# A change to a kernel

A Trainium2 kernel in raw Bass. Each change is traced through the code before it is run; then its result is given, and at the end why.

## The inputs

The reference program's inputs, by name, type and shape:

~~~text
L0_attn_hidden_states: float32 [1, 1024, 512]
L0_attn_up_w: float32 [128, 512]
L0_attn_gate_w: float32 [128, 512]
L0_attn_local_point: float32 [128]
L0_attn_local_approx_output: float32 [512, 128]
L0_attn_fuse_weight: float32 [512, 128, 6]
L0_attn_discount_factor: float32 [6]
L0_attn_ffn_gate_w: float32 [1248, 512]
L0_attn_ffn_up_w: float32 [1248, 512]
L0_attn_ffn_down_w: float32 [512, 1248]
L0_ffn_router_w: float32 [8, 512]
L0_ffn_router_b: float32 [8]
L0_ffn_A: float32 [8, 16, 512]
L0_ffn_Bm: float32 [8, 512, 16]
L1_attn_Wq: float32 [512, 512]
L1_attn_bq: float32 [512]
L1_attn_Wk: float32 [512, 512]
L1_attn_bk: float32 [512]
L1_attn_Wv: float32 [512, 512]
L1_attn_bv: float32 [512]
L1_attn_Wo: float32 [512, 512]
L1_attn_bo: float32 [512]
L1_ffn_base_W: float32 [512, 512]
L1_ffn_base_b: float32 [512]
L1_ffn_router_W: float32 [15, 512]
L1_ffn_router_b: float32 [15]
L1_ffn_A: float32 [8, 16, 512]
L1_ffn_B: float32 [8, 512, 16]
L1_ffn_expert_map: int32 [15]
~~~

## The kernel

This version passes the check below. Parts that the changes do not touch are left out, as marked.

~~~python
from contextlib import ExitStack
import numpy as np
import concourse.bass as bass
from concourse import mybir
F32 = mybir.dt.float32
F32R = mybir.dt.float32r
BF16 = mybir.dt.bfloat16
I32 = mybir.dt.int32
ALU = mybir.AluOpType
ACT = mybir.ActivationFunctionType
AX = mybir.AxisListType
P = 128
TOK, D = 1024, 512
KD = D // P
NT = TOK // P
HALF = TOK // 2
HT = HALF // P
FF = 1248
FC = -(-FF // P)
FSHORT = FF - (FC - 1) * P
ORDERS = 6
ORDER_MIN = 4
DELTA_MAX = 2.5
NE = 8
RANK = 16
SCALE0 = 8.0 / RANK
SCALE1 = 32.0 / 16.0
ROUTES = 2 * NE - 1
ROUTES_PAD = 16
HEADS, HD = 32, 16
GH = 4
GROUPS = HEADS // GH
QK_ROWS = 3 * HD
SIDE = 64
ST_ROWS = QK_ROWS + 2
DEN_COLS = GH * HALF // P
STACKS = 4
HEAD_ORDER = (0, 2, 1, 3)
EPS = 1e-5
MASKED = -1.0e30
SLOT = 1024
RESIDENT = ["lora_a", "lora_b"]
# ... lines 43 to 45 left out
RES_AT = {name: n for n, name in enumerate(RESIDENT)}
def weight_items():
    items, arrays = [], []
    def add(dest, name):
        if name not in arrays:
            arrays.append(name)
        items.append((dest, name))
    for half in range(2):
# ... lines 54 to 70 left out
ITEMS, ARRAYS = weight_items()
def lay_out_weights(w):
    def kxm(a):
        t = a.T
        return t.reshape(t.shape[0] // P, P, t.shape[1]).transpose(1, 0, 2)
# ... lines 76 to 79 left out
    at = {name: n for n, name in enumerate(ARRAYS)}
    def put(name, n, a):
        if a.ndim == 3:
            a = a.reshape(P, -1)
        out[at[name], :a.shape[0], n:n + a.shape[1]] = a
    def pair(name, left, right):
        v = out[at[name]].reshape(P, KD, 2, P)
        v[:, :, 0, :left.shape[2]] = left
        v[:, :, 1, :right.shape[2]] = right
# ... lines 89 to 122 left out
VEC_POINT, VEC_ROUTER0, VEC_ROUTER1, VEC_Q, VEC_K, VEC_V = 0, 1, 2, 3, 3 + KD, 3 + 2 * KD
VECS = VEC_V + KD
QSTEPS = [(0, j) for j in range(HT)] + [(1, j) for j in (0, 5, 1, 6, 2, 7, 3, 4)]
STEPS = len(QSTEPS)
DIAGONAL = [s for s, (half, j) in enumerate(QSTEPS) if j >= HT * half]
LAG = 2
NPROB = GH * (LAG + 1)
# ... lines 130 to 136 left out
MAX_UNITS = max_units()
UNITS = len(MAX_UNITS)
UNIT_COST = 128
MAX_START = 4
MAX_END = 3
VECTOR_COLUMNS = 400
SPLIT_AT = {(0, 0): "wo0", (0, 1): "wo1"}
INVERT_AT = (HT + LAG + 2, LAG + 3)
DIVIDE_AT = {(g, s): (g // 2 - 1, half) for g in range(2, GROUPS, 2) for half, s in ((0, 1), (1, 9))}
DIVIDE_AT[GROUPS - 1, STEPS - 2] = (KD - 1, 0)
OUT_PARTS = [(t, k) for t in range(HT) for k in range(KD - 1)]
OUT_AT = {}
for _n, (_t, _k) in enumerate(OUT_PARTS):
    OUT_AT.setdefault((GROUPS - 2, MAX_END + 3 + _n // 2), []).append((_t, _k))
    OUT_AT.setdefault((GROUPS - 1, 2 + _n * (STEPS - 2) // len(OUT_PARTS)), []).append((HT + _t, _k))
X_AFTER = (3, 4)
def step_width(s):
    half, j = QSTEPS[s]
    return HALF - max(0, P * j - HALF * half)
def per_bank(s):
    return 2 if step_width(s) <= 2 * P else 1
def score_bank(s, place):
    hh = HEAD_ORDER[place]
    return (place, 0) if per_bank(s) == 1 else (hh // 2, hh % 2)
def banks_before(g, s):
    per_group = [GH // per_bank(n) for n in range(STEPS)]
    return g * sum(per_group) + sum(per_group[:s])
RING = 3
WIDE_RING = RING + 2
WIDE_FROM = banks_before(GROUPS - 2, MAX_END + 1)
assert WIDE_FROM % RING == 0
def score_place(b):
    return b % RING if b < WIDE_FROM else (b - WIDE_FROM) % WIDE_RING
# ... lines 170 to 189 left out
MAX_PLAN = max_plan()
def extras(g, s, hh):
    todo = list(MAX_PLAN.get((g, s, hh), []))
    if 1 <= g < GROUPS - 1 and (s, hh) == (MAX_END + 2, 0):
        todo.append(("m", g + 1, 0))
    if hh == GH - 1:
        todo += [("o", t, k) for t, k in OUT_AT.get((g, s), [])]
    return todo
def psum_users():
    users = [("x", 0), ("x", 1)]
    for half in range(2):
        users += [("s", half), ("f", half * FC), ("l", half)]
        for c in range(1, FC):
            users.append(("f", half * FC + c))
            if c in X_AFTER:
                users.append(("x", 2 + 2 * half + X_AFTER.index(c)))
    users += [("r", 0)] + [(which, m) for m in range(2) for which in ("q", "k")]
    users += [("a", 0), ("w", 0)]
    for g in range(2):
        users += [("max", UNITS * g + u) for u in range(UNITS)] + [("q", 2 + g), ("m", g), ("k", 2 + g)]
    users += [(kind, k) for g in range(GROUPS) for s in range(STEPS) for hh in range(GH)
              for kind, k, part in extras(g, s, hh) if kind != "o" or part == 0]
    users = [(user, (2 * (n % 2), 2 * (n % 2) + 1)) for n, user in enumerate(users)]
    return users + [(("last", n), (2 * n, 2 * n + 1)) for n in range(2)]
USERS = psum_users()
USER_AT = {u: n for n, (u, _) in enumerate(USERS)}
def build(nc, stream, router1, x_in, vec, bias_rows, discount, expert_map, heads_dram, den_dram, out):
    nodes = ExitStack()
    with nodes:
        def sem(name):
            return nodes.enter_context(nc.semaphore(name))
        def sb(stack, name, shape, dt=F32):
            return stack.enter_context(nc.sbuf_tensor(name, shape, dt))
        ident = sb(nodes, "ident", [P, P])
# ... lines 224 to 235 left out
        vec_sb = sb(nodes, "vec_sb", [P, VECS])
# ... lines 237 to 272 left out
        block1 = ExitStack()
# ... lines 274 to 276 left out
        attn_hi = sb(block1, "attn_hi", [P, KD, TOK], F32R)
        attn_lo = sb(block1, "attn_lo", [P, KD, TOK], F32R)
        v_sb = sb(block1, "v_sb", [P, NT, HEADS // 2, 3 * HD])
        probs = sb(block1, "probs", [P, NPROB, HALF])
        u_sb = sb(block1, "u_sb", [P, 2, HALF])
        hw1 = [sb(block1, f"hw1_{n}", [P, TOK], F32R) for n in ("hi", "lo")]
        den = sb(block1, "den", [P, 2, DEN_COLS])
        u_all, den_all = stage[:, 0, :], stage[:, 1, :]
        maxcol = sb(block1, "maxcol", [P, 2, GH, NT])
        maxrest = sb(block1, "maxrest", [P, 2, GH, NT // 2])
        negm = sb(block1, "negm", [GH * NT, 2, 2, P], F32R)
# ... lines 288 to 295 left out
        slot = [nodes.enter_context(nc.psum_tensor(f"slot{n}", [P, 2, 512], F32)) for n in range(2)]
        bank = [nodes.enter_context(nc.psum_tensor(f"bank{n}", [P, 512], F32)) for n in range(4)]
        S = {name: sem(name) for name in (
# ... lines 299 to 307 left out
            "max_ready max_free max_joined m_ready m_free "
            "q_stored k_stored stacks0 stacks1 stacks2 stacks3 negm_landed0 negm_landed1 "
            "st_ready exp_done masked pv_done u_free u_landed0 u_landed1 "
            "den_landed0 den_landed1 den_inverted den_stored den_spread0 den_spread1 last_den last_f last_hi last_lo "
            "attn_f attn_hi_ready attn_lo_ready y_biased y_added o_ready o_free last_ready out_sb_ready stored dve k_ones blank "
        ).split()}
        def queries(g):
            if g % STACKS == STACKS - 1:
                return xt_hi[:, KD - 2:, :]
            return qst[:, g % STACKS]
        def keys(g):
            if g % STACKS == STACKS - 1:
                return xt_lo[:, KD - 2:, :]
            return kst[:, g % STACKS]
        def head_rows(hh, rows):
            side = hh // 2
            return slice(SIDE * side, SIDE * side + rows)
        def wide(ap, *dims):
            return bass.AP(ap.tensor, ap.offset, [ap.ap[0], *[list(d) for d in dims]])
        def slot_of(user):
            return slot[USERS[USER_AT[user]][1][0] // 2]
        def bank_of(user):
            n = USERS[USER_AT[user]][1][0]
            return slot[n // 2][:, n % 2, :]
        def freed(user):
            n = USER_AT[user]
            waits = []
            for b in USERS[n][1]:
                before = [u for u, at in USERS[:n] if b in at]
                if before:
                    kind, k = before[-1]
                    waits.append((S["t_lo"], 7 * k + 1) if kind == "s" else (S[f"{kind}_free"], k + 1))
            return waits[:1] if len(set(str(w) for w in waits)) == 1 else waits
        def h_done(k):
            half, c = k // FC, k % FC
            return (S["out_ready"], HT * (half + 1)) if c == FC - 1 else (S["h_used"], (FC - 1) * half + c + 1)
        def x_bank(q, n):
            return slot_of(("x", q))[:, n, :] if q < 6 else bank[2 * (q - 6) + n][:, :]
        def o_bank(t):
            return slot_of(("last", t // 2))[:, t % 2, :] if t < 4 else bank[t - 4][:, :]
        def score_ps(b):
            n = score_place(b)
            return bank[n][:, :] if n < RING else slot[n - RING][:, 1, :]
        def wait_slot(pe, user):
            for f in freed(user):
                pe.wait_ge(*f)
        item_at, ring_at = {}, {}
# ... lines 355 to 358 left out
        def ring_of(name, half=0):
            n = item_at[(name, half)]
            r = ring_at[n] % 2
            return n, ring_hi[:, r, :], ring_lo[:, r, :]
# ... lines 363 to 384 left out
        def res(name):
            return res_hi[:, RES_AT[name], :], res_lo[:, RES_AT[name], :]
# ... lines 387 to 389 left out
        def natural(which, m, part):
            if m % 2:
                return (attn_hi, attn_lo)[part][:, 2 + "qk".index(which), :]
            return (qst, kst)["qk".index(which)][:, 2, part, :]
        block = nodes.enter_context(nc.Block())
        @block.sync
        def _(sp):
            def weights(n):
                if n >= 2:
                    sp.wait_ge(S["w_lo"], n - 1)
                sp.dma_start(stage[:, n % 2, :], stream[ARRAYS.index(ITEMS[n][1])]).then_inc(S[f"w_landed{n % 2}"], 16)
# ... lines 401 to 441 left out
            def neg_max(g):
                sp.wait_ge(S["m_free"], g + 1)
                for side in range(2):
                    for part in range(2):
                        row = queries(g)[SIDE * side + QK_ROWS + part:SIDE * side + QK_ROWS + part + 1].bitcast(F32)
                        columns = negm[2 * NT * side:2 * NT * (side + 1), g % 2, part, :].bitcast(F32)
                        sp.dma_start(row.rearrange("p b (i n) -> p (b i) n", n=P), columns
                                     ).then_inc(S[f"negm_landed{g % 2}"], 16)
            def gather(g, half):
                e = 2 * g + half
                columns = slice(half * HALF, (half + 1) * HALF)
                rows = [HD * (GH * (g % 2) + hh) for hh in range(GH)]
                u_at = [32 * hh + HD * (hh % 2) for hh in range(GH)]
                den_at = [32 * hh + HD * ((hh + 1) % 2) for hh in range(GH)]
                sp.wait_ge(S["u_free"], e + 1)
                if e == 0:
                    sp.wait_ge(S["w_lo"], len(ITEMS))
                if g % 2 == 0 and g > 0:
                    sp.wait_ge(S["attn_lo_ready"], 2 * (g // 2 - 1) + half + 1)
                for hh in range(GH):
                    if e == 2 * GROUPS - 1:
                        sp.dma_start(den_all[rows[hh]:rows[hh] + HD, columns], u_sb[den_at[hh]:den_at[hh] + HD, half, :]
                                     ).then_inc(S["last_den"], 16)
                    else:
                        sp.dma_start(den[P // GH * hh:P // GH * (hh + 1), half, :],
                                     u_sb[den_at[hh]:den_at[hh] + 1, half, :].rearrange("p (c n) -> p c n", n=DEN_COLS)
                                     ).then_inc(S[f"den_landed{half}"], 16)
                if e == 2 * GROUPS - 1:
                    return
                for hh in range(GH):
                    sp.dma_start(u_all[rows[hh]:rows[hh] + HD, columns], u_sb[u_at[hh]:u_at[hh] + HD, half, :]
                                 ).then_inc(S[f"u_landed{half}"], 16)
            def spread_den(g, half):
                e = 2 * g + half
                sp.wait_ge(S["den_inverted"], e + 1)
                sp.dma_start(den_dram[e].rearrange("h (c n) -> (h c) n", n=DEN_COLS), den[:, half, :]
                             ).then_inc(S["den_stored"], 16)
                sp.wait_ge(S["den_stored"], 16 * (e + 1))
                to = (slice(GH * HD * (g % 2), GH * HD * (g % 2 + 1)), slice(half * HALF, (half + 1) * HALF))
                sp.dma_start(den_all[to], bass.AP(den_dram.tensor, den_dram[e, 0].offset,
                                                  [[HALF, GH], [0, HD], [1, HALF]])
                             ).then_inc(S[f"den_spread{half}"], 16)
            store("q", 0)
            store("k", 0)
# ... lines 486 to 501 left out
            for g in range(GROUPS):
                for s in range(STEPS):
# ... lines 504 to 508 left out
                        neg_max(g + 1)
                    if s == INVERT_AT[1] + 1 and g > 0:
                        spread_den(g - 1, 1)
                    if s == HT + LAG:
                        gather(g, 0)
                    if s == INVERT_AT[0] + 1:
                        spread_den(g, 0)
            def store_out(t):
                sp.wait_ge(S["out_sb_ready"], t + 1)
                sp.dma_start(out[t], x_sb[:, t, :]).then_inc(S["stored"], 16)
            gather(GROUPS - 1, 1)
            for t in range(NT):
                store_out(t)
            sp.wait_ge(S["stored"], 16 * NT)
        @block.gpsimd
        def _(pool):
            pool.memset(ident[:], 0.0).then_inc(S["ident_ready"], 1)
            pool.wait_ge(S["ident_ready"], 1)
            pool.affine_select(out=ident[:], in_=ident[:], compare_op=ALU.not_equal, fill=1.0, base=0,
                               pattern=[[-1, P]], channel_multiplier=1).then_inc(S["ident_ready"], 1)
            pool.memset(eps_col[:], EPS).then_inc(S["const_ready"], 1)
            pool.memset(prob[:], -1.0).then_inc(S["const_ready"], 1)
            pool.memset(late_row[:].rearrange("p a n -> p (a n)"), 0.0).then_inc(S["const_ready"], 1)
            pool.memset(late_key[:].rearrange("p a n -> p (a n)"), 0.0).then_inc(S["const_ready"], 1)
            pool.dma_start(vec_sb[:], vec).then_inc(S["vec_landed"], 16)
            pool.dma_start(disc[:], discount.partition_broadcast(P)).then_inc(S["vec_landed"], 16)
            pool.dma_start(map_i[:], expert_map.partition_broadcast(P)).then_inc(S["vec_landed"], 16)
            pool.dma_start(rw_stage[:], router1).then_inc(S["vec_landed"], 16)
            for part in range(2):
                rows = slice(SIDE * part, SIDE * part + SIDE)
                pool.wait_ge(S["const_ready"], 4 + 2 * part)
                pool.affine_select(out=late_row[rows], in_=late_row[rows], compare_op=ALU.not_equal, fill=1.0,
                                   base=0, pattern=[[SIDE, 2], [-1, P]], channel_multiplier=1
                                   ).then_inc(S["const_ready"], 1)
                pool.affine_select(out=late_key[rows], in_=late_key[rows], compare_op=ALU.is_ge, fill=MASKED,
                                   base=0, pattern=[[SIDE, 2], [-1, P]], channel_multiplier=1
                                   ).then_inc(S["const_ready"], 1)
            pool.wait_ge(S["const_ready"], 8)
            pool.iota(expert_id[:], pattern=[[1, NE]], base=0, channel_multiplier=0,
                      allow_small_or_imprecise_dtypes=True).then_inc(S["const_ready"], 1)
            pool.wait_ge(S["out_free"], 8)
            for n, row in enumerate((base_bc, bo_bc)):
                pool.dma_start(row, bias_rows[n].partition_broadcast(P)).then_inc(S["bias_landed"], 16)
            pool.memset(v_sb[:, :, :, HD:2 * HD].rearrange("p t h d -> p (t h) d"), 1.0).then_inc(S["k_ones"], 1)
            pool.wait_ge(S["xn_ready"], 2 * NT)
            for g in range(2):
                pool.memset(keys(g).rearrange("p b n -> p (b n)").bitcast(F32), 1.0).then_inc(S["blank"], 1)
            pool.wait_ge(S["bias_landed"], 32)
            pool.tensor_tensor(bo_bc, bo_bc, base_bc, ALU.add).then_inc(S["k_ones"], 1)
            pool.wait_ge(S["k_ones"], 2)
            for t in range(NT):
                pool.wait_ge(S["v_done"], t + 1)
                pool.tensor_tensor(x_sb[:, t, :], x_sb[:, t, :], bo_bc, ALU.add).then_inc(S["y_biased"], 1)
            for t in range(NT):
                pool.wait_ge(S["y_free"], t + 1)
                pool.wait_ge(S["y_biased"], t + 1)
                pool.tensor_tensor(x_sb[:, t, :], x_sb[:, t, :], y_sb[t % 2], ALU.add).then_inc(S["y_added"], 1)
            for g in range(GROUPS):
                for s, (half, j) in enumerate(QSTEPS):
                    if s in DIAGONAL:
                        b = GH * (STEPS * g + s) % NPROB
                        pool.wait_ge(S["exp_done"], banks_before(g, s + 1))
                        part = probs[:, b:b + GH, 0:P]
                        pool.affine_select(out=part, in_=part, compare_op=ALU.is_ge, fill=0.0, base=0,
                                           pattern=[[0, GH], [1, P]], channel_multiplier=-1
                                           ).then_inc(S["masked"], 1)
        @block.scalar
        def _(act):
            def split_hi(n):
                dest, name = ITEMS[n]
                act.wait_ge(S[f"w_landed{n % 2}"], 16 * (n // 2 + 1))
                if dest == "ring" and ring_at[n] >= 2:
                    act.wait_ge(*ring_done(ring_at[n] - 2))
                if dest == "v0":
                    act.wait_ge(S["out_free"], 8)
                if dest == "base0":
                    act.wait_ge(S["q_stored"], 32 * 2)
                    act.wait_ge(S["k_stored"], 32 * 2)
                if dest == "wo0":
                    act.wait_ge(S["k_ready"], KD)
                act.activation(destination(n)[0], stage[:, n % 2, :], ACT.Copy).then_inc(S["w_hi"], 1)
# ... lines 590 to 676 left out
            def project_hi(which, m):
                bias = vec_sb[:, VEC_Q + m:VEC_Q + m + 1] if which == "q" else vec_sb[:, VEC_K + m:VEC_K + m + 1]
                act.wait_ge(S[f"{which}_ready"], m + 1)
                if m >= 2:
                    act.wait_ge(S[f"{which}_stored"], 32 * (m - 1))
                if m == 3:
                    act.wait_ge(S["y_done"], NT)
                act.activation(natural(which, m, 0), slot_of((which, m))[:].rearrange("p a n -> p (a n)"), ACT.Identity,
                               bias=bias).then_inc(S[f"{which}_hi"], 1)
            def take_u(g, half):
                e = 2 * g + half
                act.wait_ge(S["pv_done"], STEPS * g + HT + NT * half)
                if g >= 1:
                    act.wait_ge(S[f"u_landed{half}"], 64 * g)
                    act.wait_ge(S[f"den_landed{half}"], 64 * g)
                act.activation(u_sb[:, e % 2, :], bank[3][:], ACT.Copy).then_inc(S["u_free"], 1)
            def attn_split_hi(m, half):
                k = 2 * m + half
                act.wait_ge(S["attn_f"], k + 1)
                if k == 0:
                    act.wait_ge(S["y_done"], NT)
                if m == 2:
                    act.wait_ge(S["q_stored"], 32 * KD)
                    act.wait_ge(S["k_stored"], 32 * KD)
                at = slice(half * HALF, (half + 1) * HALF)
                act.activation(attn_hi[:, m, at], u_all[:, at], ACT.Identity, bias=vec_sb[:, VEC_V + m:VEC_V + m + 1]
                               ).then_inc(S["attn_hi_ready"], 1)
            project_hi("q", 0)
            act.wait_ge(S["logit_ready"], 3)
            act.activation(prob[:, :, 0:ROUTES], logit[:, :, 0:ROUTES], ACT.Exp).then_inc(S["exp_ready"], 1)
# ... lines 707 to 734 left out
            for g in range(GROUPS):
                for s, (half, j) in enumerate(QSTEPS):
# ... lines 737 to 741 left out
                    if STEPS * g + s > LAG:
                        act.wait_ge(S["pv_done"], STEPS * g + s - LAG)
                    elif s == LAG:
                        act.wait_ge(S["y_added"], NT)
                    for place in range(GH // heads):
# ... lines 747 to 750 left out
                        act.activation(probs[:, to:to + heads, 0:n],
                                       score_ps(b)[:, 0:heads * n].rearrange("p (h n) -> p h n", n=n),
                                       ACT.Exp, scale=HD ** -0.5).then_inc(S["exp_done"], 1)
                    if (g, s - 1) in DIVIDE_AT:
                        attn_split_hi(*DIVIDE_AT[g, s - 1])
                    if (g, s) in SPLIT_AT:
                        split_hi(item_at[(SPLIT_AT[g, s], 0)])
            take_u(GROUPS - 1, 1)
            act.wait_ge(S["u_free"], 2 * GROUPS)
            for hh in range(GH):
                row, at = HD * (GH * ((GROUPS - 1) % 2) + hh), 32 * hh + HD * (hh % 2)
                act.dma_start(u_all[row:row + HD, HALF:], u_sb[at:at + HD, 1, :]).then_inc(S["u_landed1"], 16)
            for t in range(HT, NT):
                at = slice(t * P, (t + 1) * P)
                act.wait_ge(S["last_f"], t - HT + 1)
                act.activation(attn_hi[:, KD - 1, at], u_all[:, at], ACT.Identity,
                               bias=vec_sb[:, VEC_V + KD - 1:VEC_V + KD]).then_inc(S["last_hi"], 1)
        @block.tensor
        def _(pe):
            def product(out_ap, a, b, start, stop):
                pe.matmul(out_ap, a[0], b[0], start=start, stop=False)
                pe.matmul(out_ap, a[0], b[1], start=False, stop=False)
                return pe.matmul(out_ap, a[1], b[0], start=False, stop=stop)
# ... lines 774 to 791 left out
            def weight(name, half=0):
                n, hi, lo = ring_of(name, half)
                pe.wait_ge(S["w_lo"], n + 1)
                return tuple(t.rearrange("p (k m) -> p k m", k=KD) for t in (hi, lo))
# ... lines 796 to 824 left out
                def res_item(name):
                    return item_at[(f"res{RES_AT[name] // 2}", 0)]
# ... lines 827 to 874 left out
            def route_logits(n):
                return from_xt(slot_of(("r", 0))[0:ROUTES_PAD, n, :], (rw_hi, rw_lo), 0, ROUTES_PAD, n * HALF, HALF)
# ... lines 877 to 901 left out
            def maxima(u):
                g = u // UNITS
                i, slots, c, n = MAX_UNITS[u % UNITS]
                wait_slot(pe, ("max", u))
                if u % UNITS == 0:
                    pe.wait_ge(S[f"stacks{g % STACKS}"], 128 * (g // STACKS + 1) + 32 * (g % STACKS >= 2))
                    if g == 0:
                        pe.wait_ge(S["const_ready"], 8)
                diagonal = c + n == (i + 1) * P
                ps = slot_of(("max", u))
                for k, sl in enumerate(slots):
                    for side in range(2):
                        rows = slice(SIDE * side, SIDE * side + QK_ROWS)
                        last = pe.matmul(ps[:, side, k * n:(k + 1) * n], queries(g)[rows, sl, i * P:(i + 1) * P],
                                         keys(g)[rows, sl, c:c + n], start=(k == 0),
                                         stop=(k == len(slots) - 1 and not diagonal), skip_group_check=True)
                if diagonal:
                    for part in range(2):
                        for side in range(2):
                            rows = slice(SIDE * side, SIDE * side + SIDE)
                            for k in range(len(slots)):
                                last = pe.matmul(ps[:, side, (k + 1) * n - P:(k + 1) * n], late_row[rows, part, :],
                                                 late_key[rows, part, :], start=False,
                                                 stop=(part == 1 and k == len(slots) - 1), skip_group_check=True)
                last.then_inc(S["max_ready"], 1)
            def turn_maxima(g):
                pe.wait_ge(S["max_joined"], g + 1)
                wait_slot(pe, ("m", g))
                pe.transpose(slot_of(("m", g))[0:GH * NT, 0, 0:P],
                             maxcol[:, g % 2].rearrange("p h i -> p (h i)"), ident[:]).then_inc(S["m_ready"], 1)
# ... lines 932 to 994 left out
            def weigh_values(k):
                g, s = k // STEPS, k % STEPS
                half, j = QSTEPS[s]
                c0 = max(0, P * j - HALF * half)
                pe.wait_ge(S["exp_done"], banks_before(g, s + 1))
                if s in DIAGONAL:
                    pe.wait_ge(S["masked"], NT * g + DIAGONAL.index(s) + 1)
                if j == 0 and 2 * g + half > 0:
                    pe.wait_ge(S["u_free"], 2 * g + half)
                stop = s in (HT - 1, STEPS - 1)
                for hh in range(GH):
                    last = pe.matmul(bank[3][32 * hh:32 * hh + 2 * HD, c0:HALF], v_sb[:, j, (GH * g + hh) // 2, HD * (hh % 2):HD * (hh % 2 + 2)],
                                     probs[:, (GH * k + hh) % NPROB, 0:HALF - c0], start=(j == 0), stop=stop)
                last.then_inc(S["pv_done"], 1)
                return last
            def out_project(ps, t, k, start, stop):
                return product(ps, tuple(x[:, k, t * P:(t + 1) * P] for x in (attn_hi, attn_lo)),
                               tuple(x[:, k, :] for x in wo_w), start, stop)
            for g in range(GROUPS):
                for s in range(STEPS):
                    for hh in range(GH):
                        score(g, s, hh)
                        for kind, u, part in extras(g, s, hh):
                            if kind == "max":
                                maxima(u)
                            elif kind == "m":
                                turn_maxima(u)
                            elif kind == "o":
                                if part == 0:
                                    pe.wait_ge(S["w_lo"], len(ITEMS))
                                    pe.wait_ge(S["attn_lo_ready"], 2 * (KD - 2) + 1 + u // HT)
                                    wait_slot(pe, ("o", u))
                                last = out_project(slot_of(("o", u))[:, 0, :], u, part, part == 0, part == KD - 2)
# ... lines 1028 to 1032 left out
            for k in range(STEPS * GROUPS - LAG, STEPS * GROUPS):
                weigh_values(k)
            pe.wait_ge(S["attn_lo_ready"], 2 * KD - 1)
            pe.wait_ge(S["o_free"], NT)
            for t in range(HT):
                out_project(o_bank(t), t, KD - 1, True, True).then_inc(S["last_ready"], 1)
            pe.wait_ge(S["exp_done"], banks_before(GROUPS, 0))
            pe.wait_ge(S["u_free"], 2 * GROUPS)
            for t in range(HT, NT):
                pe.wait_ge(S["last_lo"], t - HT + 1)
                out_project(o_bank(t), t, KD - 1, True, True).then_inc(S["last_ready"], 1)
        @block.vector
        def _(dve):
            chain = [0]
            def then(ins):
                chain[0] += 1
                ins.then_inc(S["dve"], 1)
                dve.wait_ge(S["dve"], chain[0])
            def split_lo(n):
                dve.wait_ge(S["w_hi"], n + 1)
                hi, lo = destination(n)
                dve.tensor_tensor(lo, stage[:, n % 2, :], hi.bitcast(F32), ALU.subtract).then_inc(S["w_lo"], 1)
            def statistics(q):
                t0 = 2 * (q % 4)
# ... lines 1057 to 1066 left out
            def invert_std(q):
                t0 = 2 * (q % 4)
                dve.wait_ge(S["std_ready"], q + 1)
                then(dve.reciprocal(rstd[:, t0:t0 + 2], rstd[:, t0:t0 + 2]))
# ... lines 1071 to 1151 left out
            def take_out(t):
                dve.wait_ge(S["out_ready"], t + 1)
                dve.tensor_tensor(x_sb[:, t, :], bank[t % HT][:, :], x_sb[:, t, :], ALU.add
                                  ).then_inc(S["out_free"], 1)
# ... lines 1156 to 1273 left out
            def row_max(u):
                g = u // UNITS
                i, slots, c, n = MAX_UNITS[u % UNITS]
                dve.wait_ge(S["max_ready"], u + 1)
                if g >= 2 and u % UNITS == 0:
                    dve.wait_ge(S["m_ready"], g - 1)
                scores = slot_of(("max", u))[:, :, 0:len(slots) * n].rearrange("p b (k n) -> p b k n", n=n)
                per_head = (maxcol[:, g % 2, :, i] if c == 0 else maxrest[:, g % 2, :, i - NT // 2]
                            ).rearrange("p (b k) -> p b k", k=2)
                dve.tensor_reduce(per_head[:, :, slots[0]:slots[-1] + 1], scores, AX.X, ALU.max
                                  ).then_inc(S["max_free"], 1)
                if u % UNITS == UNITS - 1:
                    dve.wait_ge(S["max_free"], u + 1)
                    dve.tensor_tensor(maxcol[:, g % 2, :, NT // 2:], maxcol[:, g % 2, :, NT // 2:],
                                      maxrest[:, g % 2], ALU.max).then_inc(S["max_joined"], 1)
            def negate_max(g):
                row_major = slot_of(("m", g))[0:GH * NT, 0, 0:P]
                dve.wait_ge(S["m_ready"], g + 1)
                if g >= 2:
                    dve.wait_ge(S[f"negm_landed{g % 2}"], 64 * (g // 2))
                then(dve.tensor_scalar(negm[:, g % 2, 0, :], row_major, -1.0, None, ALU.mult))
                dve.scalar_tensor_tensor(negm[:, g % 2, 1, :], row_major, -1.0, negm[:, g % 2, 0, :].bitcast(F32),
                                         ALU.mult, ALU.subtract).then_inc(S["m_free"], 1)
            def invert_den(g, half):
                dve.wait_ge(S[f"den_landed{half}"], 64 * (g + 1))
                dve.reciprocal(den[:, half, :], den[:, half, :]).then_inc(S["den_inverted"], 1)
            def divide(m, half):
                at = slice(half * HALF, (half + 1) * HALF)
                dve.wait_ge(S[f"u_landed{half}"], 64 * (2 * m + 2))
                dve.wait_ge(S[f"den_spread{half}"], 16 * (2 * m + 2))
                dve.tensor_tensor(u_all[:, at], u_all[:, at], den_all[:, at], ALU.mult).then_inc(S["attn_f"], 1)
            def add_projected(t):
                dve.wait_ge(S["o_ready"], t + 1)
                dve.wait_ge(S["y_added"], NT)
                dve.tensor_tensor(x_sb[:, t, :], slot_of(("o", t))[:, 0, :], x_sb[:, t, :], ALU.add
                                  ).then_inc(S["o_free"], 1)
            def attn_split_lo(m, half):
                k = 2 * m + half
                at = slice(half * HALF, (half + 1) * HALF)
                dve.wait_ge(S["attn_hi_ready"], k + 1)
                dve.scalar_tensor_tensor(attn_lo[:, m, at], u_all[:, at], vec_sb[:, VEC_V + m:VEC_V + m + 1],
                                         attn_hi[:, m, at].bitcast(F32), ALU.add, ALU.subtract
                                         ).then_inc(S["attn_lo_ready"], 1)
            for t in range(NT):
                for u in range(UNITS * t // NT, UNITS * (t + 1) // NT):
# ... lines 1319 to 1330 left out
            for g in range(GROUPS):
                for s in range(STEPS):
                    for hh in range(GH):
                        for kind, u, k in extras(g, s, hh):
                            if kind == "max":
                                row_max(u)
                            elif kind == "m":
                                negate_max(u)
                            elif kind == "o" and k == KD - 2:
                                add_projected(u)
                    if s == INVERT_AT[1] and g > 0:
                        invert_den(g - 1, 1)
                    if s == INVERT_AT[0]:
                        invert_den(g, 0)
                    if (g, s) in DIVIDE_AT:
                        divide(*DIVIDE_AT[g, s])
                    if (g, s - 2) in DIVIDE_AT:
                        attn_split_lo(*DIVIDE_AT[g, s - 2])
                    if (g, s) in SPLIT_AT:
                        split_lo(item_at[(SPLIT_AT[g, s], 0)])
            attn_split_lo(KD - 1, 0)
            def take_out_project(t):
                dve.wait_ge(S["last_ready"], t + 1)
                dve.tensor_tensor(x_sb[:, t, :], o_bank(t), x_sb[:, t, :], ALU.add).then_inc(S["out_sb_ready"], 1)
            dve.wait_ge(S["o_free"], NT)
            for t in range(HT):
                take_out_project(t)
            dve.wait_ge(S["last_den"], 16 * GH)
            dve.wait_ge(S["u_landed1"], 64 * GROUPS)
            dve.wait_ge(S["den_spread1"], 16 * (GROUPS - 1))
            for t in range(HT, NT):
                at = slice(t * P, (t + 1) * P)
                rows = slice(GH * HD * ((GROUPS - 1) % 2), GH * HD * ((GROUPS - 1) % 2 + 1))
                then(dve.reciprocal(den_all[rows, at], den_all[rows, at]))
                dve.tensor_tensor(u_all[:, at], u_all[:, at], den_all[:, at], ALU.mult).then_inc(S["last_f"], 1)
                dve.wait_ge(S["last_hi"], t - HT + 1)
                dve.scalar_tensor_tensor(attn_lo[:, KD - 1, at], u_all[:, at], vec_sb[:, VEC_V + KD - 1:VEC_V + KD],
                                         attn_hi[:, KD - 1, at].bitcast(F32), ALU.add, ALU.subtract
                                         ).then_inc(S["last_lo"], 1)
                if t > HT:
                    take_out_project(t - 1)
            take_out_project(NT - 1)
def kernel(**inputs):
    import concourse.bacc as bacc
    from concourse.bass_utils import run_bass_kernel_spmd
    w = {k: np.asarray(v) for k, v in inputs.items()}
    stream, router1 = lay_out_weights(w)
    vec = np.zeros((P, VECS), np.float32)
    vec[:, VEC_POINT] = w["L0_attn_local_point"]
    vec[FSHORT:FSHORT + NE, VEC_ROUTER0] = w["L0_ffn_router_b"]
    vec[:ROUTES, VEC_ROUTER1] = w["L1_ffn_router_b"]
    vec[:, VEC_Q:VEC_Q + KD] = w["L1_attn_bq"].reshape(KD, P).T
    vec[:, VEC_K:VEC_K + KD] = w["L1_attn_bk"].reshape(KD, P).T
    vec[:, VEC_V:VEC_V + KD] = w["L1_attn_bv"].reshape(KD, P).T
    arrays = {
        "stream": stream, "router1": router1.reshape(P, -1),
        "x": np.ascontiguousarray(w["L0_attn_hidden_states"].reshape(NT, P, D)), "vec": vec,
        "bias_rows": np.stack([w["L1_ffn_base_b"], w["L1_attn_bo"]]),
        "discount": w["L0_attn_discount_factor"], "expert_map": w["L1_ffn_expert_map"],
    }
    nc = bacc.Bacc("TRN2", target_bir_lowering=False, num_devices=1,
                   dynamic_dma_scratch_size=2048)
    args = [nc.dram_tensor(f"in_{n}", a.shape, mybir.dt.from_np(a.dtype), kind="ExternalInput").ap()
            for n, a in arrays.items()]
    y = nc.dram_tensor("out_y", (NT, P, D), F32, kind="ExternalOutput").ap()
    heads_dram = nc.dram_tensor("heads_dram", (KD, 2, 2 * GH, 2 * HD, TOK), F32).ap()
    den_dram = nc.dram_tensor("den_dram", (2 * GROUPS, GH, HALF), F32).ap()
    build(nc, *args, heads_dram, den_dram, y)
    result = run_bass_kernel_spmd(nc, [{f"in_{n}": a for n, a in arrays.items()}], core_ids=[0])
    return result.results[0]["out_y"].reshape(1, TOK, D)
~~~

## The check

Each version is built for the chip and then run in the instruction-level simulator with its race detector on. The run must end, and the outputs must be finite and agree with the reference within bounds. A version can fail by a data race, a semaphore race, a deadlock, NaN or inf, wrong values, a read of memory that it has not written, or a refusal by the build. The simulator fills memory that was never written with NaN and refuses most reads of bytes that still belong to an earlier tile.

## Change 1, to the kernel above

~~~diff
--- before.py
+++ after.py
@@ -143,7 +143,12 @@
 SPLIT_AT = {(0, 0): "wo0", (0, 1): "wo1"}
 INVERT_AT = (HT + LAG + 2, LAG + 3)
 DIVIDE_AT = {(g, s): (g // 2 - 1, half) for g in range(2, GROUPS, 2) for half, s in ((0, 1), (1, 9))}
-DIVIDE_AT[GROUPS - 1, STEPS - 2] = (KD - 1, 0)
+DIVIDE_AT[GROUPS - 1, 1] = (KD - 1, 0)
+DIVIDE_AT[GROUPS - 1, 9] = (KD - 1, 1)
+TURN_AT = (GROUPS - 1, HT + LAG)
+TURN_BACK_AT = (GROUPS - 1, HT + LAG + 1)
+UPPER_HI_AT = (GROUPS - 1, HT + LAG + 2)
+UPPER_LO_AT = (GROUPS - 1, HT + LAG + 3)
 OUT_PARTS = [(t, k) for t in range(HT) for k in range(KD - 1)]
 OUT_AT = {}
 for _n, (_t, _k) in enumerate(OUT_PARTS):
@@ -194,6 +199,10 @@
         todo.append(("m", g + 1, 0))
     if hh == GH - 1:
         todo += [("o", t, k) for t, k in OUT_AT.get((g, s), [])]
+        if (g, s) == TURN_AT:
+            todo.append(("n", 0, 0))
+        if (g, s) == TURN_BACK_AT:
+            todo.append(("b", 0, 0))
     return todo
 def psum_users():
     users = [("x", 0), ("x", 1)]
@@ -209,8 +218,7 @@
         users += [("max", UNITS * g + u) for u in range(UNITS)] + [("q", 2 + g), ("m", g), ("k", 2 + g)]
     users += [(kind, k) for g in range(GROUPS) for s in range(STEPS) for hh in range(GH)
               for kind, k, part in extras(g, s, hh) if kind != "o" or part == 0]
-    users = [(user, (2 * (n % 2), 2 * (n % 2) + 1)) for n, user in enumerate(users)]
-    return users + [(("last", n), (2 * n, 2 * n + 1)) for n in range(2)]
+    return [(user, (2 * (n % 2), 2 * (n % 2) + 1)) for n, user in enumerate(users)]
 USERS = psum_users()
 USER_AT = {u: n for n, (u, _) in enumerate(USERS)}
 def build(nc, stream, router1, x_in, vec, bias_rows, discount, expert_map, heads_dram, den_dram, out):
@@ -281,6 +289,8 @@
         u_sb = sb(block1, "u_sb", [P, 2, HALF])
         hw1 = [sb(block1, f"hw1_{n}", [P, TOK], F32R) for n in ("hi", "lo")]
         den = sb(block1, "den", [P, 2, DEN_COLS])
+        by_token = sb(block1, "by_token", [P, GH * HD * (HT + 1)])
+        inverse = sb(block1, "inverse", [P, GH * HT])
         u_all, den_all = stage[:, 0, :], stage[:, 1, :]
         maxcol = sb(block1, "maxcol", [P, 2, GH, NT])
         maxrest = sb(block1, "maxrest", [P, 2, GH, NT // 2])
@@ -308,7 +318,8 @@
             "max_ready max_free max_joined m_ready m_free "
             "q_stored k_stored stacks0 stacks1 stacks2 stacks3 negm_landed0 negm_landed1 "
             "st_ready exp_done masked pv_done u_free u_landed0 u_landed1 "
-            "den_landed0 den_landed1 den_inverted den_stored den_spread0 den_spread1 last_den last_f last_hi last_lo "
+            "den_landed0 den_landed1 den_inverted den_stored den_spread0 den_spread1 "
+            "cleared n_ready n_free b_ready upper_hi b_free "
             "attn_f attn_hi_ready attn_lo_ready y_biased y_added o_ready o_free last_ready out_sb_ready stored dve k_ones blank "
         ).split()}
         def queries(g):
@@ -344,10 +355,18 @@
         def x_bank(q, n):
             return slot_of(("x", q))[:, n, :] if q < 6 else bank[2 * (q - 6) + n][:, :]
         def o_bank(t):
-            return slot_of(("last", t // 2))[:, t % 2, :] if t < 4 else bank[t - 4][:, :]
+            if t in (HT, HT + 1):
+                return bank[t - 2][:, :]
+            n = t % HT if t < HT else t - HT - 2
+            return slot[n // 2][:, n % 2, :]
         def score_ps(b):
             n = score_place(b)
             return bank[n][:, :] if n < RING else slot[n - RING][:, 1, :]
+        def turned_ps(kind, half):
+            return slot_of((kind, 0))[:, 0, :] if half == 0 else bank["nb".index(kind)][:, :]
+        upper = slice(GH * HD, 2 * GH * HD)
+        def divided(m):
+            return (slice(0, GH * HD), 2 * m + 1) if m == KD - 1 else (slice(0, P), 2 * m + 2)
         def wait_slot(pe, user):
             for f in freed(user):
                 pe.wait_ge(*f)
@@ -459,15 +478,9 @@
                 if g % 2 == 0 and g > 0:
                     sp.wait_ge(S["attn_lo_ready"], 2 * (g // 2 - 1) + half + 1)
                 for hh in range(GH):
-                    if e == 2 * GROUPS - 1:
-                        sp.dma_start(den_all[rows[hh]:rows[hh] + HD, columns], u_sb[den_at[hh]:den_at[hh] + HD, half, :]
-                                     ).then_inc(S["last_den"], 16)
-                    else:
-                        sp.dma_start(den[P // GH * hh:P // GH * (hh + 1), half, :],
-                                     u_sb[den_at[hh]:den_at[hh] + 1, half, :].rearrange("p (c n) -> p c n", n=DEN_COLS)
-                                     ).then_inc(S[f"den_landed{half}"], 16)
-                if e == 2 * GROUPS - 1:
-                    return
+                    sp.dma_start(den[P // GH * hh:P // GH * (hh + 1), half, :],
+                                 u_sb[den_at[hh]:den_at[hh] + 1, half, :].rearrange("p (c n) -> p c n", n=DEN_COLS)
+                                 ).then_inc(S[f"den_landed{half}"], 16)
                 for hh in range(GH):
                     sp.dma_start(u_all[rows[hh]:rows[hh] + HD, columns], u_sb[u_at[hh]:u_at[hh] + HD, half, :]
                                  ).then_inc(S[f"u_landed{half}"], 16)
@@ -509,14 +522,13 @@
                         neg_max(g + 1)
                     if s == INVERT_AT[1] + 1 and g > 0:
                         spread_den(g - 1, 1)
-                    if s == HT + LAG:
+                    if s == HT + LAG and g < GROUPS - 1:
                         gather(g, 0)
-                    if s == INVERT_AT[0] + 1:
+                    if s == INVERT_AT[0] + 1 and g < GROUPS - 1:
                         spread_den(g, 0)
             def store_out(t):
                 sp.wait_ge(S["out_sb_ready"], t + 1)
                 sp.dma_start(out[t], x_sb[:, t, :]).then_inc(S["stored"], 16)
-            gather(GROUPS - 1, 1)
             for t in range(NT):
                 store_out(t)
             sp.wait_ge(S["stored"], 16 * NT)
@@ -559,6 +571,7 @@
             for t in range(NT):
                 pool.wait_ge(S["v_done"], t + 1)
                 pool.tensor_tensor(x_sb[:, t, :], x_sb[:, t, :], bo_bc, ALU.add).then_inc(S["y_biased"], 1)
+            pool.memset(by_token[:, 0:GH * HD], 0.0).then_inc(S["cleared"], 1)
             for t in range(NT):
                 pool.wait_ge(S["y_free"], t + 1)
                 pool.wait_ge(S["y_biased"], t + 1)
@@ -699,8 +712,13 @@
                     act.wait_ge(S["q_stored"], 32 * KD)
                     act.wait_ge(S["k_stored"], 32 * KD)
                 at = slice(half * HALF, (half + 1) * HALF)
-                act.activation(attn_hi[:, m, at], u_all[:, at], ACT.Identity, bias=vec_sb[:, VEC_V + m:VEC_V + m + 1]
-                               ).then_inc(S["attn_hi_ready"], 1)
+                rows = divided(m)[0]
+                act.activation(attn_hi[rows, m, at], u_all[rows, at], ACT.Identity,
+                               bias=vec_sb[rows, VEC_V + m:VEC_V + m + 1]).then_inc(S["attn_hi_ready"], 1)
+            def upper_hi(half, a, b):
+                act.wait_ge(S["b_ready"], half + 1)
+                act.activation(attn_hi[upper, KD - 1, half * HALF + a:half * HALF + b], turned_ps("b", half)[upper, a:b],
+                               ACT.Identity, bias=vec_sb[upper, VEC_V + KD - 1:VEC_V + KD]).then_inc(S["upper_hi"], 1)
             project_hi("q", 0)
             act.wait_ge(S["logit_ready"], 3)
             act.activation(prob[:, :, 0:ROUTES], logit[:, :, 0:ROUTES], ACT.Exp).then_inc(S["exp_ready"], 1)
@@ -753,18 +771,13 @@
                                        ACT.Exp, scale=HD ** -0.5).then_inc(S["exp_done"], 1)
                     if (g, s - 1) in DIVIDE_AT:
                         attn_split_hi(*DIVIDE_AT[g, s - 1])
+                    if (g, s) == UPPER_HI_AT:
+                        upper_hi(0, 0, HALF)
                     if (g, s) in SPLIT_AT:
                         split_hi(item_at[(SPLIT_AT[g, s], 0)])
             take_u(GROUPS - 1, 1)
-            act.wait_ge(S["u_free"], 2 * GROUPS)
-            for hh in range(GH):
-                row, at = HD * (GH * ((GROUPS - 1) % 2) + hh), 32 * hh + HD * (hh % 2)
-                act.dma_start(u_all[row:row + HD, HALF:], u_sb[at:at + HD, 1, :]).then_inc(S["u_landed1"], 16)
-            for t in range(HT, NT):
-                at = slice(t * P, (t + 1) * P)
-                act.wait_ge(S["last_f"], t - HT + 1)
-                act.activation(attn_hi[:, KD - 1, at], u_all[:, at], ACT.Identity,
-                               bias=vec_sb[:, VEC_V + KD - 1:VEC_V + KD]).then_inc(S["last_hi"], 1)
+            for n in range(2):
+                upper_hi(1, n * 2 * P, (n + 1) * 2 * P)
         @block.tensor
         def _(pe):
             def product(out_ap, a, b, start, stop):
@@ -1010,6 +1023,20 @@
             def out_project(ps, t, k, start, stop):
                 return product(ps, tuple(x[:, k, t * P:(t + 1) * P] for x in (attn_hi, attn_lo)),
                                tuple(x[:, k, :] for x in wo_w), start, stop)
+            def turn_numerators(half):
+                pe.wait_ge(S["u_free"], 2 * (GROUPS - 1) + half + 1)
+                for t in range(HT):
+                    last = pe.transpose(turned_ps("n", half)[:, t * P:(t + 1) * P], u_sb[:, half, t * P:(t + 1) * P],
+                                        ident[:])
+                last.then_inc(S["n_ready"], 1)
+            def turn_back(half):
+                pe.wait_ge(S["n_free"], half + 1)
+                if half == 0:
+                    pe.wait_ge(S["cleared"], 1)
+                for t in range(HT):
+                    last = pe.transpose(turned_ps("b", half)[:, t * P:(t + 1) * P],
+                                        by_token[:, GH * HD * t:GH * HD * (t + 2)], ident[:])
+                last.then_inc(S["b_ready"], 1)
             for g in range(GROUPS):
                 for s in range(STEPS):
                     for hh in range(GH):
@@ -1019,6 +1046,12 @@
                                 maxima(u)
                             elif kind == "m":
                                 turn_maxima(u)
+                            elif kind == "n":
+                                wait_slot(pe, ("n", 0))
+                                turn_numerators(0)
+                            elif kind == "b":
+                                wait_slot(pe, ("b", 0))
+                                turn_back(0)
                             elif kind == "o":
                                 if part == 0:
                                     pe.wait_ge(S["w_lo"], len(ITEMS))
@@ -1033,13 +1066,20 @@
             for k in range(STEPS * GROUPS - LAG, STEPS * GROUPS):
                 weigh_values(k)
             pe.wait_ge(S["attn_lo_ready"], 2 * KD - 1)
+            pe.wait_ge(S["b_free"], 1)
             pe.wait_ge(S["o_free"], NT)
+            pe.wait_ge(S["exp_done"], banks_before(GROUPS, 0))
             for t in range(HT):
                 out_project(o_bank(t), t, KD - 1, True, True).then_inc(S["last_ready"], 1)
-            pe.wait_ge(S["exp_done"], banks_before(GROUPS, 0))
-            pe.wait_ge(S["u_free"], 2 * GROUPS)
+                if t == 1:
+                    turn_numerators(1)
+            turn_back(1)
+            pe.wait_ge(S["attn_lo_ready"], 2 * KD)
             for t in range(HT, NT):
-                pe.wait_ge(S["last_lo"], t - HT + 1)
+                if t % 2 == 0:
+                    pe.wait_ge(S["b_free"], 2 + (t - HT) // 2)
+                if t >= HT + 2:
+                    pe.wait_ge(S["out_sb_ready"], t - HT - 1)
                 out_project(o_bank(t), t, KD - 1, True, True).then_inc(S["last_ready"], 1)
         @block.vector
         def _(dve):
@@ -1299,9 +1339,27 @@
                 dve.reciprocal(den[:, half, :], den[:, half, :]).then_inc(S["den_inverted"], 1)
             def divide(m, half):
                 at = slice(half * HALF, (half + 1) * HALF)
-                dve.wait_ge(S[f"u_landed{half}"], 64 * (2 * m + 2))
-                dve.wait_ge(S[f"den_spread{half}"], 16 * (2 * m + 2))
-                dve.tensor_tensor(u_all[:, at], u_all[:, at], den_all[:, at], ALU.mult).then_inc(S["attn_f"], 1)
+                rows, groups = divided(m)
+                dve.wait_ge(S[f"u_landed{half}"], 64 * groups)
+                dve.wait_ge(S[f"den_spread{half}"], 16 * groups)
+                dve.tensor_tensor(u_all[rows, at], u_all[rows, at], den_all[rows, at], ALU.mult
+                                  ).then_inc(S["attn_f"], 1)
+            def divide_by_token(half):
+                dve.wait_ge(S["n_ready"], half + 1)
+                if half == 1:
+                    dve.wait_ge(S["b_ready"], 1)
+                ps = turned_ps("n", half)
+                then(dve.reciprocal(inverse[:].rearrange("p (a b) -> p a b", b=2), wide(ps[:, HD:], (4 * HD, 2 * HT), (HD, 2))))
+                dve.tensor_tensor(by_token[:, GH * HD:].rearrange("p (a b d) -> p a b d", b=2, d=HD),
+                                  wide(ps, (4 * HD, 2 * HT), (3 * HD, 2), (1, HD)),
+                                  wide(inverse[:], (2, 2 * HT), (1, 2), (0, HD)), ALU.mult).then_inc(S["n_free"], 1)
+            def upper_lo(half, a, b, count):
+                at = slice(half * HALF + a, half * HALF + b)
+                dve.wait_ge(S["upper_hi"], count)
+                dve.scalar_tensor_tensor(attn_lo[upper, KD - 1, at], turned_ps("b", half)[upper, a:b],
+                                         vec_sb[upper, VEC_V + KD - 1:VEC_V + KD],
+                                         attn_hi[upper, KD - 1, at].bitcast(F32), ALU.add, ALU.subtract
+                                         ).then_inc(S["b_free"], 1)
             def add_projected(t):
                 dve.wait_ge(S["o_ready"], t + 1)
                 dve.wait_ge(S["y_added"], NT)
@@ -1311,8 +1369,9 @@
                 k = 2 * m + half
                 at = slice(half * HALF, (half + 1) * HALF)
                 dve.wait_ge(S["attn_hi_ready"], k + 1)
-                dve.scalar_tensor_tensor(attn_lo[:, m, at], u_all[:, at], vec_sb[:, VEC_V + m:VEC_V + m + 1],
-                                         attn_hi[:, m, at].bitcast(F32), ALU.add, ALU.subtract
+                rows = divided(m)[0]
+                dve.scalar_tensor_tensor(attn_lo[rows, m, at], u_all[rows, at], vec_sb[rows, VEC_V + m:VEC_V + m + 1],
+                                         attn_hi[rows, m, at].bitcast(F32), ALU.add, ALU.subtract
                                          ).then_inc(S["attn_lo_ready"], 1)
             for t in range(NT):
                 for u in range(UNITS * t // NT, UNITS * (t + 1) // NT):
@@ -1336,40 +1395,33 @@
                                 row_max(u)
                             elif kind == "m":
                                 negate_max(u)
+                            elif kind == "n":
+                                divide_by_token(0)
                             elif kind == "o" and k == KD - 2:
                                 add_projected(u)
                     if s == INVERT_AT[1] and g > 0:
                         invert_den(g - 1, 1)
-                    if s == INVERT_AT[0]:
+                    if s == INVERT_AT[0] and g < GROUPS - 1:
                         invert_den(g, 0)
+                    if (g, s) == UPPER_LO_AT:
+                        upper_lo(0, 0, HALF, 1)
                     if (g, s) in DIVIDE_AT:
                         divide(*DIVIDE_AT[g, s])
                     if (g, s - 2) in DIVIDE_AT:
                         attn_split_lo(*DIVIDE_AT[g, s - 2])
                     if (g, s) in SPLIT_AT:
                         split_lo(item_at[(SPLIT_AT[g, s], 0)])
-            attn_split_lo(KD - 1, 0)
             def take_out_project(t):
                 dve.wait_ge(S["last_ready"], t + 1)
                 dve.tensor_tensor(x_sb[:, t, :], o_bank(t), x_sb[:, t, :], ALU.add).then_inc(S["out_sb_ready"], 1)
             dve.wait_ge(S["o_free"], NT)
-            for t in range(HT):
+            take_out_project(0)
+            divide_by_token(1)
+            take_out_project(1)
+            for n in range(2):
+                upper_lo(1, n * 2 * P, (n + 1) * 2 * P, n + 2)
+            for t in range(2, NT):
                 take_out_project(t)
-            dve.wait_ge(S["last_den"], 16 * GH)
-            dve.wait_ge(S["u_landed1"], 64 * GROUPS)
-            dve.wait_ge(S["den_spread1"], 16 * (GROUPS - 1))
-            for t in range(HT, NT):
-                at = slice(t * P, (t + 1) * P)
-                rows = slice(GH * HD * ((GROUPS - 1) % 2), GH * HD * ((GROUPS - 1) % 2 + 1))
-                then(dve.reciprocal(den_all[rows, at], den_all[rows, at]))
-                dve.tensor_tensor(u_all[:, at], u_all[:, at], den_all[:, at], ALU.mult).then_inc(S["last_f"], 1)
-                dve.wait_ge(S["last_hi"], t - HT + 1)
-                dve.scalar_tensor_tensor(attn_lo[:, KD - 1, at], u_all[:, at], vec_sb[:, VEC_V + KD - 1:VEC_V + KD],
-                                         attn_hi[:, KD - 1, at].bitcast(F32), ALU.add, ALU.subtract
-                                         ).then_inc(S["last_lo"], 1)
-                if t > HT:
-                    take_out_project(t - 1)
-            take_out_project(NT - 1)
 def kernel(**inputs):
     import concourse.bacc as bacc
     from concourse.bass_utils import run_bass_kernel_spmd
~~~

### Trace

1. Hunks in order.
- `DIVIDE_AT` gains (7,1)→(3,0) and (7,9)→(3,1). New steps: TURN (7,6), TURN_BACK (7,7), UPPER_HI (7,8), UPPER_LO (7,9).
- `extras` and `psum_users`: users ("n",0), ("b",0) added, "last" users dropped.
- New tiles `by_token` [128,320] and `inverse` [128,16], 1344 bytes per partition; six new semaphores.
- `o_bank` remapped; `turned_ps`, `upper`=64:128 and `divided` added.
- SP: no gather or spread for group 7. Pool: memset of `by_token[:,0:64]`.
- ACT: row-limited split, `upper_hi`. PE: `turn_numerators`, `turn_back`, new tail. DVE: `divide_by_token`, `upper_lo`, new tail.

2. Constants. HT=4, STEPS=12, GROUPS=8, KD=4, LAG=2, INVERT_AT=(8,5). WIDE_FROM=banks_before(6,4), so groups 6 and 7 put scores in bank0..2, `slot[0][:,1]` and `slot[1][:,1]`. The new half-0 users take `[:,0,:]` of their slot, outside that ring. The SBUF total cannot be formed from the printed lines.

3. Order of out parts. OUT_PARTS has 12 entries; group 7 places entry n at step 2+n*10//12: 2,2,3,4,5,6,7,7,8,9,10,11. So o4 is at steps 2,2,3; o5 at 4,5,6; o6 at 7,7,8; o7 at 9,10,11. At step 6 the list is (o5,2), n. At step 7 it is (o6,0), (o6,1), b. The user order is o4, o5, n, o6, b, o7, with slots alternating: o4, n, b on slot A, and o5, o6, o7 on slot B. Does b write into the open o6 group? It does not: the slots differ. `freed` gives n←`o_free`≥5, o6←`o_free`≥6, b←`n_free`≥1, o7←`o_free`≥7.

4. Do those waits cycle? DVE runs `add_projected(4)` at step 3, then at step 6 `add_projected(5)` and `divide_by_token(0)`, which needs `n_ready`≥1. PE's `turn_numerators(0)` needs `u_free`≥15, that is `take_u(7,0)`. Its call site and the in-loop `weigh_values` call are left out. The printed wait is `pv_done`≥84+4=88. ACT's printed wait at step s is `pv_done`≥84+s−2, and the tail runs only the last LAG calls, so k=87 is issued two steps after step 3, near step 5. If `take_u` sits at step 6 on ACT, it can be held only by the Exp calls of step 6, whose scores PE issues before the hh=3 extras. If it sat later than step 6, PE would hang; SP's gather at s=HT+LAG points to step 6 without proving it.

5. Early divide (3,0) at (7,1). `divided(3)` gives rows 0:64 and groups 7: `u_landed0`≥448 and `den_spread0`≥112. Gathers g=0..6 give 7×64=448 and spreads give 7×16=112, both final totals reached in group 6. Group 6 is even, so its rows are 0:64. The overwrite guard in `gather(6,0)` is `attn_lo_ready`≥5 and is unchanged.

6. Divide (3,1) at (7,9). `u_landed1`≥448 needs gather(6,1); `invert_den(6,1)` is at (7,5) and `spread_den(6,1)` at (7,6), giving `den_spread1`=112. Increment order on DVE: (6,1) k=4, (6,9) k=5, (7,1) k=6, (7,9) k=7, so `attn_f`, `attn_hi_ready` and `attn_lo_ready` reach k+1 in the right order. The hi split of k=7 is at step 10 and the lo split at step 11, both inside the loop. `take_u(7,half)` waits `u_landed`/`den_landed`≥448, which are still met without the removed ACT DMAs.

7. Layout of the turn. `u_sb` has head hh at partitions 32hh..32hh+31; u is at +16·(hh%2) and den at the other 16. After the transpose each 128-column block holds: h0 u 0, den 16; h1 den 32, u 48; h2 u 64, den 80; h3 den 96, u 112.
- Reciprocal input: offset 16, steps (64,8),(16,2) → columns 64a+16 and 64a+32, the dens of the even and odd head. The largest is 480.
- Numerators: (64,8),(48,2),(1,16) → 64a+d and 64a+48+d, largest 511.
- `inverse` index 2a+b broadcast over d; the output is 8×2×16=256 columns at 64..319, token tile t at 64+64t, in head order.
One PSUM tensor input per instruction, fp32 throughout, and `then` orders the reciprocal before its reader. The dens are sums of exponentials, nonzero.

8. Turn back. Input `by_token[:,64t:64t+128]`: output rows 64:128 are tile t's heads; rows 0:64 are the memset zeros or tile t−1 and are never read. t=3 ends at 320. Group 7 is odd, so rows 64:128 of chunk 3 are right, with the bias taken on the same rows. Written before read: `cleared`≥1 and `n_free`≥half+1. Four transposes share one bank with disjoint columns and nothing accumulates, which the Trainium skill's "PSUM — Partial Sum Buffer" allows. `upper_lo`'s SBUF inputs all start at partition 64.

9. Half-0 hazards. `turn_back(0)` overwrites slot A after `n_free`≥1. ACT reads after `b_ready`≥1 and DVE reads after `upper_hi`≥1, so they are sequential. `u_sb[:,0]` is not rewritten later. `by_token` is rewritten in half 1 after `b_ready`≥1. `inverse` is rewritten after `n_ready`≥2; PE issued that transpose after passing `n_free`≥1. The tail's write of slot A follows `b_free`≥1.

10. PE tail banks. o_bank: t0 slot0[0], t1 slot0[1], t2 slot1[0], t3 slot1[1], t4 bank2, t5 bank3, t6 slot0[0], t7 slot0[1]. All follow the final `exp_done` and `o_free`≥8. `turn_numerators(1)` writes bank0 after `u_free`≥16, which also frees bank3 for t5. t6 waits `out_sb_ready`≥1 and t7 ≥2, matching the readers of t0 and t1. t0..3 read half-0 columns: lower rows by `attn_lo_ready`≥7, upper by `b_free`≥1. t4,5 wait `b_free`≥2 and t6,7 ≥3, lower rows `attn_lo_ready`≥8. Hi parts are covered through DVE's waits on ACT. No cycle: DVE's `divide_by_token(1)` follows `take_out_project(0)` and needs only PE work issued after t=1.

11. Two readers of bank1. `turned_ps("b",1)` is `bank[1]`. ACT's tail runs `upper_hi(1,0,256)` then `upper_hi(1,256,512)`; each waits only `b_ready`≥2. Their increments make `upper_hi` 2 and 3. DVE's `upper_lo(1,0,256,2)` waits `upper_hi`≥2 and reads `bank[1][64:128,0:256]`. Is ACT's second read, `bank[1][64:128,256:512]`, ordered against that? ACT has no wait on `b_free` or any DVE semaphore, and DVE waits only for the first activation. ACT's second instruction starts as its first ends, the moment DVE is released. Same bank, quadrants 2 and 3 on both sides. The Trainium skill's "PSUM — Partial Sum Buffer" states that a ScalarE read with a VectorE read on one bank and quadrant collides even at disjoint columns. No printed line closes this. `upper_lo` for n=1 waits `upper_hi`≥3 and is clear of it.

12. Weighing. Counts, layouts and byte-level hazards close in steps 3 to 10. Space and the placement of `take_u` are unseen and remain minor possibilities for a refusal or a hang. The one open fault in printed code is step 11: unordered ACT and DVE accesses to bank1 in the same quadrants, on any schedule. It is read against read on disjoint bytes, so a detector that tracks only bytes or only writes would pass it; the check lists bank conflicts as races. The forecast is a PSUM bank conflict in the tail, with a pass as the next most likely outcome.

Verdict before the run: it fails with a data race (chance of passing: 40 in 100).

### Result

The version failed with a data race.

~~~text
PsumBankConflict: PSUM bank conflict (core 0): DVE READ(bank1) and the earlier Activation READ(bank1) both use PSUM bank 5, partitions 64-95, and nothing orders them: the earlier instruction is Activation instruction #496 and engine DVE is only synchronized with Activation instructions through #495.
Prior Instruction I-1924 : ACT Activation wait:S[b_ready]>=2 out=[dt.float32r@attn_hi_set+265984:[[4096, 64], [1, 256]]] in=[dt.float32@bank1_set+33024:[[512, 64], [1, 256]], dt.float32@vec_sb_set+974:[[15, 64], [1, 1]], 1, 0] func=ActivationFunctionType.Identity  update:S[upper_hi]++1
Current Instruction I-7201 : DVE TensorScalarPtr wait:S[upper_hi]>=2 out=[dt.float32r@attn_lo_set+265728:[[4096, 64], [1, 256]]] in=[dt.float32@bank1_set+32768:[[512, 64], [1, 256]], dt.float32@vec_sb_set+974:[[15, 64], [1, 1]], dt.float32@attn_hi_set+265728:[[4096, 64], [1, 256]]] op0=AluOpType.add reverse0=False op1=AluOpType.subtract reverse1=False apply_transpose=False is_tensor_scalar_addr=False is_scalar_tensor_tensor=True is_tensor_tensor_scan=False negate_second_output=False  update:S[b_free]++1
~~~

## Trying a fix

Step 11 found this fault. I-7201 is its `upper_lo(1, 0, 256, 2)`, I-1924 its second `upper_hi`, at offset 33024, 256 floats past 32768. `upper_hi`>=2 covers Activation #495 only, not #496. Count 3 covers both; the other printed `upper_lo` already waits for its last reader.

~~~diff
--- before.py
+++ after.py
@@ -1420,5 +1420,5 @@
             take_out_project(1)
             for n in range(2):
-                upper_lo(1, n * 2 * P, (n + 1) * 2 * P, n + 2)
+                upper_lo(1, n * 2 * P, (n + 1) * 2 * P, 3)
             for t in range(2, NT):
                 take_out_project(t)
~~~

Both DVE reads of `bank1` now follow all three `upper_hi` increments, so no Activation read of that bank stays unordered. Activation waits only for `b_ready`>=2 there, which PE gives after `n_free`>=2, so no cycle forms. `b_free` still reaches 2 and 3 for PE's last four tiles. The remaining risk is a fault behind this one: the last output projections, their bank reuse, or the values in the turned rows. Chance of passing: 90 in 100.

The patched version passed the check.

The patched version passed, though it was not run on a chip. The check reported no second fault. The patch cures the fault: while both pieces share `bank[1]`, the two reads need an order, and the patch puts DVE's read last. It gives up the overlap of the first tail `upper_lo` with the second `upper_hi`. "Activation #495 only" is too narrow: the message says "through #495". With the count `n + 2` kept, a wait on `b_free` ≥ 2 before the second tail `upper_hi` would likely mend it instead, untested; together with the count 3 it would deadlock.

## Why change 1 failed

Two engines may not touch one PSUM bank and 32-partition quadrant at once, read against read and disjoint columns included. The rule comes from the message and the Trainium skill's "PSUM — Partial Sum Buffer"; by that page a chip raises `PSUM_COLLISION` and colliding readers mostly get wrong data. Before the change, both splits of the last chunk's upper half read `u_all` in SBUF, so no bank was shared.

The trace in hindsight. Step 11 decided it and holds. Step 2 is loose on the wide ring: `WIDE_FROM` is `banks_before(GROUPS - 2, MAX_END + 1)`, so group 6 puts scores in the two slots only from step 4 on; group 7 does so throughout. One side remark of step 4 is too strong: a `take_u` later than step 6 need not hang PE, since a call at the head of step 7, before ACT's `pv_done` wait, would by the printed waits be held only by the Exp calls of step 6. Step 12 says that "the check lists bank conflicts as races"; the printed check names only data races and semaphore races. Step 4 rested on left-out lines, the call sites of `take_u` and the in-loop `weigh_values`; step 2 could not form the SBUF total. The runs settle step 12's doubts: the detector reports read against read on disjoint columns, the build accepted the space, and the patched version ran to its end, so the `take_u` placement causes no hang. The trace named no second fault, and the patched version showed none.

To carry over. When a PSUM result is split into column pieces so that ScalarE and VectorE can work in a pipeline, check each VectorE read against ScalarE's next piece: in the same bank and quadrant they need a semaphore order or separate banks, even as two reads of disjoint columns.
